# A change to a kernel

A Trainium2 kernel in Tile for eight cores. Each change is traced through the code before it is run; then its result is given, and at the end why.

## The reference

~~~python
import numpy as np
import jax
import jax.numpy as jnp
def _softmax(x, axis=-1):
    return jax.nn.softmax(x, axis=axis)
def _gelu(x):
    return jax.nn.gelu(x, approximate=True)
def _silu(x):
    return jax.nn.silu(x)
def _sigmoid(x):
    return jax.nn.sigmoid(x)
def _layernorm(x, axis=-1, eps=1e-05):
    m = jnp.mean(x, axis=axis, keepdims=True)
    v = jnp.var(x, axis=axis, keepdims=True)
    return (x - m) / jnp.sqrt(v + eps)
def _scatter_add(tgt, idx, src, axis=0):
    return tgt.at[idx].add(src)
def _segment_sum(src, seg, n):
    return jax.ops.segment_sum(src, seg, n)
kernel_name = 'mk_sandwich_d1_jaxref_r8_87afa9'
def setup_float32(seed: int=0):
    np.random.seed(seed)
    _w = jnp.asarray
    def _L0_attn_setup():
        import jax, jax.numpy as jnp
        import numpy as np
        from jax import lax
        D_MODEL = 128
        N_HEADS = 8
        D_HEAD = 64
        D_INNER = N_HEADS * D_HEAD
        B, T = (4, 512)
        LN_EPS = 1e-05
        NORM_EPS = 1e-12
        key = jax.random.key(0)
        ks = jax.random.split(key, 6)
        s_proj = (2.0 / (D_MODEL + D_INNER)) ** 0.5
        x = jax.random.normal(ks[0], (B, T, D_MODEL), jnp.float32)
        Wq = jax.random.normal(ks[1], (D_MODEL, D_INNER), jnp.float32) * s_proj
        Wk = jax.random.normal(ks[2], (D_MODEL, D_INNER), jnp.float32) * s_proj
        Wv = jax.random.normal(ks[3], (D_MODEL, D_INNER), jnp.float32) * s_proj
        Wa = jax.random.normal(ks[4], (D_MODEL, D_INNER), jnp.float32) * s_proj
        ba = jnp.full((D_INNER,), 3.0, jnp.float32)
        Wo = jax.random.normal(ks[5], (D_INNER, D_MODEL), jnp.float32) * s_proj
        gamma = jnp.ones((D_MODEL,), jnp.float32)
        beta = jnp.zeros((D_MODEL,), jnp.float32)
        return {'x': x, 'Wq': Wq, 'Wk': Wk, 'Wv': Wv, 'Wa': Wa, 'ba': ba, 'Wo': Wo, 'gamma': gamma, 'beta': beta}
    _L0_attn_in = _L0_attn_setup()
    def _L0_ffn_setup():
        import jax, jax.numpy as jnp
        import numpy as np
        B, S, D = (1, 256, 128)
        E, K, F = (8, 2, 176)
        NS = 2
        SCALE = 2.5
        def _swiglu_mlp(x, wg, wu, wd):
            return jax.nn.silu(x @ wg) * (x @ wu) @ wd
        key = jax.random.key(0)
        ks = jax.random.split(key, 8)
        s = 0.02
        return {'hidden_states': jax.random.normal(ks[0], (B, S, D), jnp.float32), 'gate_w': jax.random.normal(ks[1], (E, D), jnp.float32) * s, 'w_gate': jax.random.normal(ks[2], (E, D, F), jnp.float32) * s, 'w_up': jax.random.normal(ks[3], (E, D, F), jnp.float32) * s, 'w_down': jax.random.normal(ks[4], (E, F, D), jnp.float32) * s, 'sw_gate': jax.random.normal(ks[5], (D, F * NS), jnp.float32) * s, 'sw_up': jax.random.normal(ks[6], (D, F * NS), jnp.float32) * s, 'sw_down': jax.random.normal(ks[7], (F * NS, D), jnp.float32) * s}
    _L0_ffn_in = _L0_ffn_setup()
    _d = {'L0_attn_x': _L0_attn_in['x'], 'L0_attn_Wq': _L0_attn_in['Wq'], 'L0_attn_Wk': _L0_attn_in['Wk'], 'L0_attn_Wv': _L0_attn_in['Wv'], 'L0_attn_Wa': _L0_attn_in['Wa'], 'L0_attn_ba': _L0_attn_in['ba'], 'L0_attn_Wo': _L0_attn_in['Wo'], 'L0_attn_gamma': _L0_attn_in['gamma'], 'L0_attn_beta': _L0_attn_in['beta'], 'L0_ffn_gate_w': _L0_ffn_in['gate_w'], 'L0_ffn_w_gate': _L0_ffn_in['w_gate'], 'L0_ffn_w_up': _L0_ffn_in['w_up'], 'L0_ffn_w_down': _L0_ffn_in['w_down'], 'L0_ffn_sw_gate': _L0_ffn_in['sw_gate'], 'L0_ffn_sw_up': _L0_ffn_in['sw_up'], 'L0_ffn_sw_down': _L0_ffn_in['sw_down']}
    _x0 = _d['L0_attn_x']
    _d['L0_attn_x'] = jax.random.normal(jax.random.fold_in(jax.random.key(0), 1), (8, 1024, 128), dtype=_x0.dtype)
    del _x0
    return _d
def reference_float32(L0_attn_x, L0_attn_Wq, L0_attn_Wk, L0_attn_Wv, L0_attn_Wa, L0_attn_ba, L0_attn_Wo, L0_attn_gamma, L0_attn_beta, L0_ffn_gate_w, L0_ffn_w_gate, L0_ffn_w_up, L0_ffn_w_down, L0_ffn_sw_gate, L0_ffn_sw_up, L0_ffn_sw_down):
    def _L0_attn_ref(x, Wq, Wk, Wv, Wa, ba, Wo, gamma, beta):
        import jax, jax.numpy as jnp
        import numpy as np
        from jax import lax
        D_MODEL = 128
        N_HEADS = 8
        D_HEAD = 64
        D_INNER = N_HEADS * D_HEAD
        B, T = (4, 512)
        LN_EPS = 1e-05
        NORM_EPS = 1e-12
        Bx, Tx, _ = x.shape
        residual = x
        mu = jnp.mean(x, axis=-1, keepdims=True)
        var = jnp.var(x, axis=-1, keepdims=True)
        xn = (x - mu) / jnp.sqrt(var + LN_EPS) * gamma + beta
        def heads(y):
            return jnp.moveaxis(y.reshape(Bx, Tx, N_HEADS, D_HEAD), 1, 0)
        q = heads(xn @ Wq)
        k = heads(xn @ Wk)
        v = heads(xn @ Wv)
        alpha = jax.nn.sigmoid(heads(xn @ Wa + ba))
        knorm = jnp.linalg.norm(k, axis=-1, keepdims=True)
        k = k / jnp.maximum(knorm, NORM_EPS)
        def step(S, inp):
            q_t, k_t, v_t, a_t = inp
            S = a_t[..., None] * S + k_t[..., None] * v_t[..., None, :]
            o_t = jnp.einsum('bhji,bhj->bhi', S, q_t)
            return (S, o_t)
        S0 = jnp.zeros((Bx, N_HEADS, D_HEAD, D_HEAD), x.dtype)
        _, outs = lax.scan(step, S0, (q, k, v, alpha))
        out = jnp.moveaxis(outs, 0, 1).reshape(Bx, Tx, D_INNER) @ Wo
        return out + residual
    def _L0_ffn_ref(hidden_states, gate_w, w_gate, w_up, w_down, sw_gate, sw_up, sw_down):
        import jax, jax.numpy as jnp
        import numpy as np
        B, S, D = (1, 256, 128)
        E, K, F = (8, 2, 176)
        NS = 2
        SCALE = 2.5
        def _swiglu_mlp(x, wg, wu, wd):
            return jax.nn.silu(x @ wg) * (x @ wu) @ wd
        identity = hidden_states
        x = hidden_states.reshape(-1, hidden_states.shape[-1])
        T = x.shape[0]
        logits = x.astype(jnp.float32) @ gate_w.astype(jnp.float32).T
        scores = jax.nn.softmax(logits, axis=-1)
        topk_w, topk_i = jax.lax.top_k(scores, K)
        topk_w = topk_w / (topk_w.sum(-1, keepdims=True) + 1e-20) * SCALE
        combine = jnp.zeros((T, E), jnp.float32).at[jnp.arange(T)[:, None], topk_i].set(topk_w)
        g = jax.nn.silu(jnp.einsum('td,edf->etf', x, w_gate)) * jnp.einsum('td,edf->etf', x, w_up)
        expert_out = jnp.einsum('etf,efd->etd', g, w_down)
        y = jnp.einsum('te,etd->td', combine, expert_out).astype(x.dtype)
        y = y.reshape(identity.shape)
        return y + _swiglu_mlp(identity, sw_gate, sw_up, sw_down)
    x = L0_attn_x
    x = x + _layernorm(_L0_attn_ref(_layernorm(x, axis=-1), L0_attn_Wq, L0_attn_Wk, L0_attn_Wv, L0_attn_Wa, L0_attn_ba, L0_attn_Wo, L0_attn_gamma, L0_attn_beta), axis=-1)
    x = x + _layernorm(_L0_ffn_ref(_layernorm(x, axis=-1), L0_ffn_gate_w, L0_ffn_w_gate, L0_ffn_w_up, L0_ffn_w_down, L0_ffn_sw_gate, L0_ffn_sw_up, L0_ffn_sw_down), axis=-1)
    return x
_drawn_inputs = setup_float32
def setup_float32(seed=0):
    import zlib
    import numpy as np
    out = dict(_drawn_inputs(seed))
    spreads = {'L0_attn_ba': (3.0, 0.2), 'L0_attn_gamma': (1.0, 0.2), 'L0_attn_beta': (0.0, 0.1)}
    factors = {}
    for name, (base, spread) in spreads.items():
        noise = np.random.default_rng([zlib.crc32(name.encode()), seed]).standard_normal(out[name].shape)
        drawn = base * np.exp(spread * noise) if base else spread * noise
        out[name] = jnp.asarray(drawn.astype(out[name].dtype))
    for name, factor in factors.items():
        out[name] = (out[name] * factor).astype(out[name].dtype)
    return out
def setup_inputs():
    return {k: jnp.asarray(v).astype(jnp.bfloat16) for k, v in setup_float32(0).items()}
def reference(**inputs):
    out = reference_float32(**{k: v.astype(jnp.float32) for k, v in inputs.items()})
    return jax.tree.map(lambda v: v.astype(jnp.bfloat16), out)
~~~

## The kernel

This version passes the check below.

~~~python
from contextlib import ExitStack
import concourse.bass as bass
import concourse.tile as tile
from concourse import mybir
BF = mybir.dt.bfloat16
F32 = mybir.dt.float32
FH = mybir.dt.float16
ALU = mybir.AluOpType
ACT = mybir.ActivationFunctionType
AX = mybir.AxisListType
PE = mybir.EngineType.PE
T = 1024
D = 128
DH = 64
NC = 8
E = 8
LN_EPS = 1e-5
GROUP = [list(range(8))]
ROWS = [128, 128, 96] + [128] * 11
def input_shard_spec():
    return {"L0_attn_x": (("core_a", "core_b", "hbm"), None, None)}
def kernel(tc, ins, outs):
    nc = tc.nc
    out = outs[0]
    V, S, G, P = nc.vector, nc.scalar, nc.gpsimd, nc.tensor
    def bc(ap, shape):
        return ap.broadcast_to(shape)
    with (
        tc.sbuf_pool(name="const", bufs=1) as cst,
        tc.sbuf_pool(name="work", bufs=1) as wk,
        tc.psum_pool(name="ps", bufs=1) as ps,
        ExitStack() as stack,
    ):
        wide = [stack.enter_context(tc.psum_pool(name="wide", bufs=1))]
        def big(name, dtype=F32, shape=None):
            return wide[0].tile(shape or [128, 1024], dtype, name=name, tag="big", bufs=3)
        def single(name, tag, dtype=F32, shape=None):
            return wide[0].tile(shape or [128, 512], dtype, name=name, tag=tag, bufs=3 if tag == "g" else 2)
        def small(name, dtype=F32, shape=None):
            return ps.tile(shape or [128, 512], dtype, name=name, tag="small", bufs=2)
        x = cst.tile([128, NC, D], BF, name="x")
        gam = cst.tile([128, 1], BF, name="gam")
        bet = cst.tile([128, 1], BF, name="bet")
        wz = cst.tile([128, 512], BF, name="wz")
        bap = cst.tile([128, 512], BF, name="bap")
        ws = {n: cst.tile([128, 512], BF, name=n) for n in ("Wa", "Wk", "Wq", "Wv")}
        wo = cst.tile([128, 4, 128], BF, name="wo")
        gw = cst.tile([E, D], BF, name="gw")
        wg = cst.tile([128, 14, 128], BF, name="wg")
        wu = cst.tile([128, 14, 128], BF, name="wu")
        wd = cst.tile([128, 14, 128], BF, name="wd")
        def load_inputs():
            V.memset(wz[:], 0.0)
            V.memset(bap[:], 0.0)
            xsrc = ins["L0_attn_x"][0, :, :].rearrange("(h p c) d -> p h c d", h=2, p=128)
            nc.sync.dma_start(out=x[:, 0:4, :], in_=xsrc[:, 0, :, :])
            nc.scalar.dma_start(out=x[:, 4:8, :], in_=xsrc[:, 1, :, :])
            nc.sync.dma_start(out=gam[:], in_=ins["L0_attn_gamma"][:].unsqueeze(1))
            nc.sync.dma_start(out=bet[:], in_=ins["L0_attn_beta"][:].unsqueeze(1))
            nc.sync.dma_start(out=ws["Wa"][:], in_=ins["L0_attn_Wa"][:, :])
            nc.sync.dma_start(out=bap[0:1, :], in_=ins["L0_attn_ba"][:].unsqueeze(0))
            for n in ("Wk", "Wq", "Wv"):
                nc.sync.dma_start(out=ws[n][:], in_=ins["L0_attn_" + n][:, :])
            nc.sync.dma_start(out=wo[:], in_=ins["L0_attn_Wo"][:, :].rearrange("(h p) d -> p h d", p=128))
            nc.sync.dma_start(out=gw[:], in_=ins["L0_ffn_gate_w"][:, :])
        def load_ffn():
            sd = ins["L0_ffn_sw_down"]
            ed = ins["L0_ffn_w_down"].rearrange("e f d -> f e d")
            nc.sync.dma_start(out=wd[:, 0:2, :], in_=sd[0:256, :].rearrange("(a f) d -> f a d", a=2))
            nc.sync.dma_start(out=wd[0:96, 2, :], in_=sd[256:352, :])
            nc.sync.dma_start(out=wd[:, 3:11, :], in_=ed[0:128, :, :])
            for t in range(3):
                nc.sync.dma_start(out=wd[:, 11 + t, :], in_=ins["L0_ffn_w_down"][:, 128 + 16 * t:144 + 16 * t, :])
            for w, sn, en in ((wg, "sw_gate", "w_gate"), (wu, "sw_up", "w_up")):
                s_ = ins["L0_ffn_" + sn]
                e_ = ins["L0_ffn_" + en].rearrange("e d f -> d e f")
                nc.sync.dma_start(out=w[:, 0:2, :], in_=s_[:, 0:256].rearrange("d (a f) -> d a f", a=2))
                nc.sync.dma_start(out=w[:, 2, 0:96], in_=s_[:, 256:352])
                nc.sync.dma_start(out=w[:, 3:11, :], in_=e_[:, :, 0:128])
                for t in range(3):
                    nc.sync.dma_start(out=w[:, 11 + t, :].rearrange("d (e j) -> d e j", e=E), in_=e_[:, :, 128 + 16 * t:144 + 16 * t])
        ident = cst.tile([128, 128], BF, name="ident")
        idh = cst.tile([128, 128], FH, name="idh")
        nidh = cst.tile([128, 128], FH, name="nidh")
        tri = cst.tile([128, 128], BF, name="tri")
        trc = cst.tile([128, 128], BF, name="trc")
        row0 = cst.tile([128, 128], BF, name="row0")
        ones2 = cst.tile([128, 2], BF, name="ones2")
        mhalf = cst.tile([128, 8], F32, name="mhalf")
        epsc = cst.tile([128, 1], F32, name="epsc")
        gamf = cst.tile([128, 1], F32, name="gamf")
        betf = cst.tile([128, 1], F32, name="betf")
        def constants():
            G.memset(ident[:], 0.0)
            G.affine_select(out=ident[:], in_=ident[:], compare_op=ALU.not_equal, fill=1.0, base=0,
                            pattern=[[-1, 128]], channel_multiplier=1)
            G.memset(tri[:], 1.0)
            G.affine_select(out=tri[:], in_=tri[:], compare_op=ALU.is_ge, fill=0.0, base=0,
                            pattern=[[1, 128]], channel_multiplier=-1)
            V.memset(mhalf[:], -0.5)
            V.memset(ones2[:], 0.0)
            V.memset(ones2[0:64, 0:1], 1.0)
            V.memset(ones2[64:128, 1:2], 1.0)
            V.memset(row0[:], 0.0)
            V.memset(row0[0:1, :], 1.0)
            V.memset(epsc[:], LN_EPS)
            V.tensor_copy(idh[:], ident[:])
            V.tensor_scalar(out=nidh[:], in0=ident[:], scalar1=-0.5, scalar2=None, op0=ALU.mult)
        def late_constants():
            V.tensor_scalar(out=trc[:], in0=tri[:], scalar1=-0.5, scalar2=None, op0=ALU.add)
            for hp in range(4):
                V.memset(Dg[hp][:, 0:1], 0.0)
            G.memset(wd[96:128, 2, :], 0.0)
        st = wk.tile([128, NC, 6], F32, name="st")
        mv = wk.tile([128, NC, 2], F32, name="mv")
        ve = wk.tile([128, 2, NC], F32, name="ve")
        rs = wk.tile([128, 2, NC], F32, name="rs")
        xc = wk.tile([128, NC, D], F32, name="xc")
        z = wk.tile([128, NC, D], FH, name="z")
        xa = wk.tile([128, NC, D], FH, name="xa")
        xnT = wk.tile([128, T], FH, name="xnT")
        sp = wk.tile([128, NC, 512], BF, name="sp")
        Sl = [wk.tile([128, DH, 3], FH, name=f"Sl{hp}") for hp in range(4)]
        Su = [wk.tile([128, DH, 4], FH, name=f"Su{hp}") for hp in range(4)]
        oT = wk.tile([128, 4, T], FH, name="oT")
        ss = wk.tile([128, 3, NC], F32, name="ss")
        rr = wk.tile([128, 3, NC], F32, name="rr")
        x1c = wk.tile([128, NC, D], F32, name="x1c")
        x1 = wk.tile([128, NC, D], F32, name="x1")
        hb = wk.tile([128, NC, D], FH, name="hb")
        hT = wk.tile([128, T], FH, name="hT")
        junk = wk.tile([128, 128], F32, name="junk")
        cw = wk.tile([128, NC, E], BF, name="cw")
        cT = wk.tile([E, T], BF, name="cT")
        cd = nc.dram_tensor("cdram", [E, T], BF)
        cb = wk.tile([128, E, T], BF, name="cb")
        woc = cst.tile([128, 4, 128], FH, name="woc")
        wdc = cst.tile([128, 14, 128], BF, name="wdc")
        gwT = cst.tile([128, E], BF, name="gwT")
        PIECES = [(0, 0, 4), (1, 0, 2), (1, 2, 2)]
        res = [wk.tile([128, n, D], BF, name=f"res{k}") for k, (_, _, n) in enumerate(PIECES)]
        allr = [wk.tile([128, 8, n, D], BF, name=f"allr{k}") for k, (_, _, n) in enumerate(PIECES)]
        def ln_stats(c):
            V.bn_stats(out=st[:, c, :], in_=x[:, c, :])
        def ln_rs(a, n, on_act):
            sl = slice(a, a + n)
            for c in range(a, a + n):
                V.bn_aggr(out=mv[:, c, :], in_=st[:, c, :])
            V.tensor_scalar(out=ve[:, 0, sl], in0=mv[:, sl, 1], scalar1=1.0 + LN_EPS, scalar2=LN_EPS * LN_EPS,
                            op0=ALU.mult, op1=ALU.add)
            if on_act:
                S.activation(out=ve[:, 0, sl], in_=ve[:, 0, sl], func=ACT.Ln)
                S.activation(out=rs[:, 0, sl], in_=ve[:, 0, sl], func=ACT.Exp, scale=-0.5)
            else:
                G.tensor_tensor(out=rs[:, 0, sl], in0=ve[:, 0, sl], in1=mhalf[:, 0:n], op=ALU.pow)
        def ln_z(c, eng):
            eng.tensor_scalar(out=z[:, c, :], in0=x[:, c, :], scalar1=mv[:, c, 0:1], scalar2=rs[:, 0, c:c + 1],
                              op0=ALU.subtract, op1=ALU.mult)
        zp = {}
        def ln_t(c):
            if c % 2 == 0:
                zp[c // 2] = small("zp", FH, [128, 256])
            P.transpose(zp[c // 2][:, (c % 2) * 128:(c % 2 + 1) * 128], z[:, c, :], idh[:])
        def ln_evac(h, j, on_act):
            o = xnT[:, h * 512:(h + 1) * 512].rearrange("d (p c) -> d c p", c=4)[:, 2 * j:2 * j + 2, :]
            i = zp[2 * h + j][:].rearrange("d (c p) -> d c p", c=2)
            if on_act:
                S.activation(out=o, in_=i, func=ACT.Identity, scale=gamf[:], bias=betf[:])
            else:
                V.tensor_scalar(out=o, in0=i, scalar1=gamf[:], scalar2=betf[:], op0=ALU.mult, op1=ALU.add)
        def gates(c):
            ap_ = big("aps", shape=[128, 2, 512])
            for i in range(2):
                P.matmul(ap_[:, i, :], xnT[:, (c + i) * 128:(c + i + 1) * 128], ws["Wa"][:], start=True, stop=False)
                P.matmul(ap_[:, i, :], row0[:], bap[:], start=False, stop=True)
            S.activation(out=sp[:, c:c + 2, :], in_=ap_[:], func=ACT.Softplus, scale=-1.0)
        def proj_half(t, w, hp, i):
            P.matmul(t[:, i * 512:(i + 1) * 512], ws[w][:, hp * 128:(hp + 1) * 128], xnT[:, i * 512:(i + 1) * 512],
                     start=True, stop=True)
        def proj(w, hp, name):
            t = big(name)
            for i in range(2):
                proj_half(t, w, hp, i)
            return t
        sq01 = [wk.tile([128, T], BF, name=f"sq{hp}", tag="sq", bufs=4) for hp in range(2)]
        sq23 = wk.tile([128, 2, T], BF, name="sq23", tag="ek", bufs=2)
        sq = [sq01[0][:], sq01[1][:], sq23[:, 0, :], sq23[:, 1, :]]
        def ksquare(hp, kp, eng):
            kc = wk.tile([128, T], BF, name="kc", tag="ktT", bufs=2)
            V.tensor_copy(kc[:], kp[:])
            eng.tensor_tensor(out=sq[hp], in0=kc[:], in1=kc[:], op=ALU.mult)
        kc0 = wk.tile([128, T], BF, name="kc", tag="ktT", bufs=2)
        def ksquare_half(i):
            t, c = small("knh"), slice(i * 512, (i + 1) * 512)
            P.matmul(t[:], ws["Wk"][:, 0:128], xnT[:, c], start=True, stop=True)
            V.tensor_copy(kc0[:, c], t[:])
            V.tensor_tensor(out=sq01[0][:, c], in0=kc0[:, c], in1=kc0[:, c], op=ALU.mult)
        def ksquare23_mm(i):
            t = big("kn", shape=[128, 2, 512])
            for j in range(2):
                P.matmul(t[:, j, :], ws["Wk"][:, (2 + j) * 128:(3 + j) * 128], xnT[:, i * 512:(i + 1) * 512], start=True, stop=True)
            return t
        def ksquare23(i, t, on_act):
            if on_act:
                S.activation(out=sq23[:, :, i * 512:(i + 1) * 512], in_=t[:], func=ACT.Square)
            else:
                kc = wk.tile([128, 2, 512], BF, name="kc", tag="ktT", bufs=2)
                V.tensor_copy(kc[:], t[:])
                G.tensor_tensor(out=sq23[:, :, i * 512:(i + 1) * 512], in0=kc[:], in1=kc[:], op=ALU.mult)
        lnr = {}
        nps = {}
        def norms_mm(hps):
            np_ = small("nps")[:, 0:16 * len(hps)].rearrange("p (c n) -> p c n", c=NC)
            nps[hps[0]] = np_
            for j, hp in enumerate(hps):
                for c in range(NC):
                    P.matmul(np_[:, c, 2 * j:2 * j + 2], sq[hp][:, c * 128:(c + 1) * 128], ones2[:], start=True, stop=True,
                             skip_group_check=True)
        def norms_ln(hps):
            nrm = wk.tile([128, NC, 2 * len(hps)], F32, name=f"nrm{hps[0]}")
            ln = wk.tile([128, NC, 2 * len(hps)], FH, name=f"lnr{hps[0]}")
            V.tensor_scalar(out=nrm[:], in0=nps[hps[0]], scalar1=1e-24, scalar2=None, op0=ALU.max)
            S.activation(out=ln[:], in_=nrm[:], func=ACT.Ln)
            for j, hp in enumerate(hps):
                lnr[hp] = ln[:, :, 2 * j:2 * j + 2]
        qt = [wk.tile([128, T], BF, name=f"qt{hp}") for hp in range(4)]
        kt = [wk.tile([128, T], BF, name=f"kt{hp}") for hp in range(4)]
        vv = [wk.tile([128, NC, 2, DH], FH, name=f"v{hp}") for hp in range(4)]
        Dg = [wk.tile([128, NC], F32, name=f"Dg{hp}") for hp in range(4)]
        l1s, lbs, eqs, eks, kTs = {}, {}, {}, {}, {}
        def decay_sum(hp):
            l1s[hp] = big("l1")
            for c in range(NC):
                P.matmul(l1s[hp][:, c * 128:(c + 1) * 128], sp[:, c, hp * 128:(hp + 1) * 128], trc[:], start=(c % 4 == 0), stop=False,
                         skip_group_check=True)
        def norm_spread(hp, eng):
            lbs[hp] = wk.tile([128, NC, 2, DH], FH, name="lb", tag="sq", bufs=4)
            eng.tensor_copy(lbs[hp][:], bc(lnr[hp].unsqueeze(3), [128, NC, 2, DH]))
        def decay_q(hp):
            eqs[hp] = wk.tile([128, T], F32, name="eq", bufs=2)
            S.activation(out=eqs[hp][:], in_=l1s[hp][:], func=ACT.Exp, scale=-1.0)
        def decay_acc(hp):
            for c in range(NC):
                P.matmul(l1s[hp][:, c * 128:(c + 1) * 128], lbs[hp][:, c, :, :], nidh[:], start=False, stop=True,
                         skip_group_check=True)
        def decay_k(hp):
            eks[hp] = wk.tile([128, T], F32, name="ek", bufs=2)
            S.activation(out=eks[hp][:], in_=l1s[hp][:], func=ACT.Exp)
        def chunk_decay(hp):
            G.tensor_tensor(out=Dg[hp][:, 1:NC], in0=eqs[hp][:, 127:T - 128:128], in1=eqs[hp][:, 255:T:128], op=ALU.mult)
        qps = {}
        def q_mm(hp):
            qps[hp] = proj("Wq", hp, "qp")
        def q_dve(hp):
            V.tensor_tensor(out=qt[hp][:], in0=qps[hp][:], in1=eqs[hp][:], op=ALU.mult)
        kps = {}
        def k_mm(hp):
            kps[hp] = proj("Wk", hp, "kp")
        def k_dve(hp):
            V.tensor_tensor(out=kt[hp][:], in0=kps[hp][:], in1=eks[hp][:], op=ALU.mult)
        def vproj(hp):
            hs = slice(hp * 128, (hp + 1) * 128)
            vp = big("vp", shape=[128, NC, 2, DH])
            for c in range(NC):
                P.matmul(vp[:, c, :, :], xnT[:, c * 128:(c + 1) * 128], ws["Wv"][:, hs], start=True, stop=True)
            S.activation(out=vv[hp][:], in_=vp[:], func=ACT.Copy)
        tps = {}
        def ktrans(hp):
            ktrans_mm(hp)
            ktrans_copy(hp)
        def ktrans_mm(hp):
            tp = small("tp", BF, [128, NC, 128])
            for c in range(NC):
                P.transpose(tp[:, c, :], kt[hp][:, c * 128:(c + 1) * 128], ident[:])
            tps[hp] = tp
        def ktrans_copy(hp):
            tp = tps[hp]
            kTs[hp] = wk.tile([128, NC, 128], BF, name="ktT", tag="ktT", bufs=2)
            S.activation(out=kTs[hp][:], in_=tp[:], func=ACT.Copy)
        Dbs = {}
        def spread_decay(hp):
            Dbs[hp] = wk.tile([128, DH, NC - 1], F32, name="Db", bufs=4)
            G.tensor_copy(Dbs[hp][:], bc(Dg[hp][:, 0:NC - 1].unsqueeze(1), [128, DH, NC - 1]))
        ups = {}
        def states(hp):
            up = small("up", shape=[128, DH, NC - 1])
            for c in range(NC - 1):
                for e in range(2):
                    P.matmul(up[64 * e:64 * e + 64, :, c], kTs[hp][:, c, 64 * e:64 * e + 64], vv[hp][:, c, e, :],
                             start=True, stop=True, skip_group_check=True)
            ups[hp] = up
        def states_scan(hp):
            Db, up = Dbs[hp], ups[hp]
            Sh = wk.tile([128, DH, NC - 1], F32, name="Sh", bufs=2)
            V.tensor_tensor_scan(out=Sh[:].rearrange("p i c -> p (i c)"), data0=Db[:].rearrange("p i c -> p (i c)"),
                                 data1=up[:].rearrange("p i c -> p (i c)"), initial=0.0, op0=ALU.mult, op1=ALU.add)
            for t, a, b in ((Sl, 0, 3), (Su, 3, 7)):
                eng = V if hp == 3 and a == 0 else G
                eng.tensor_tensor(out=t[hp][:], in0=Sh[:, :, a:b],
                                  in1=bc(Dg[hp][:, a + 1:b + 1].unsqueeze(1), [128, DH, b - a]), op=ALU.mult)
        Ats = {}
        def scores(hp, h, pool_mask=False):
            sc = big("sc", shape=[128, 2, 4, 128])
            for i in range(4):
                c = 4 * h + i
                for e in range(2):
                    P.matmul(sc[:, e, i, :], kt[hp][64 * e:64 * e + 64, c * 128:(c + 1) * 128],
                             qt[hp][64 * e:64 * e + 64, c * 128:(c + 1) * 128], start=True, stop=True)
            At = wk.tile([128, 2, 4, 128], FH, name="At", bufs=5)
            Ats[hp, h] = At
            a8, s8 = At[:].rearrange("p e c t -> p (e c) t"), sc[:].rearrange("p e c t -> p (e c) t")
            if pool_mask:
                Af = wk.tile([128, 8, 128], F32, name="Af", tag=("ek" if hp == 2 else "eq"), bufs=2)
                S.activation(out=Af[:], in_=s8, func=ACT.Copy)
                G.affine_select(out=a8, in_=Af[:], compare_op=ALU.is_ge, fill=0.0, base=0, pattern=[[0, 8], [1, 128]],
                                channel_multiplier=-1)
            else:
                V.tensor_tensor(out=a8, in0=s8, in1=bc(tri[:].unsqueeze(1), [128, 8, 128]), op=ALU.mult)
        ops_ = {}
        def outputs(hp, h, alloc=None):
            op_, At = (alloc or small)("op", shape=[128, 4, 128]), Ats[hp, h]
            op_ = op_ if alloc else op_[:]
            ops_[hp, h] = op_
            first = [True, True]
            for i in range(4):
                c = 4 * h + i
                for e in range(2):
                    P.matmul(op_[64 * e:64 * e + 64, i, :], vv[hp][:, c, e, :], At[:, e, i, :],
                             start=first[e], stop=(c == 0), skip_group_check=True)
                    first[e] = False
            for c in range(max(1, 4 * h), 4 * h + 4):
                for e in range(2):
                    sb = Sl[hp][64 * e:64 * e + 64, :, c - 1] if c < 4 else Su[hp][64 * e:64 * e + 64, :, c - 4]
                    P.matmul(op_[64 * e:64 * e + 64, c % 4, :], sb,
                             qt[hp][64 * e:64 * e + 64, c * 128:(c + 1) * 128],
                             start=False, stop=True, skip_group_check=True)
        def out_copy(hp, h):
            S.activation(out=oT[:, hp, h * 512:(h + 1) * 512], in_=ops_[hp, h], func=ACT.Copy)
        wm = wk.tile([128, 18], F32, name="wm")
        def row_means(src, a, b, o):
            V.tensor_reduce(out=wm[:, o + a:o + b], in_=src[:, a:b, :], axis=AX.X, op=ALU.add)
        tsum = wk.tile([128, 10, 64], F32, name="tsum")
        def row_means_pool():
            G.tensor_tensor(out=tsum[:], in0=wd[:, 4:14, 0:64], in1=wd[:, 4:14, 64:128], op=ALU.add)
            w = 32
            while w > 1:
                G.tensor_tensor(out=tsum[:, :, 0:w], in0=tsum[:, :, 0:w], in1=tsum[:, :, w:2 * w], op=ALU.add)
                w //= 2
            G.tensor_tensor(out=wm[:, 8:18].unsqueeze(2), in0=tsum[:, :, 0:1], in1=tsum[:, :, 1:2], op=ALU.add)
        def center(dst, src, a, b, o):
            G.tensor_scalar(out=wm[:, o + a:o + b], in0=wm[:, o + a:o + b], scalar1=1.0 / D, scalar2=None, op0=ALU.mult)
            G.tensor_tensor(out=dst[:, a:b, :], in0=src[:, a:b, :], in1=bc(wm[:, o + a:o + b].unsqueeze(2), [128, b - a, 128]),
                            op=ALU.subtract)
        def residuals():
            G.tensor_scalar(out=ve[:, 1, :], in0=mv[:, :, 1], scalar1=LN_EPS, scalar2=None, op0=ALU.add)
            G.tensor_scalar(out=va[:], in0=mv[:, :, 1], scalar1=1.0 + LN_EPS, scalar2=None, op0=ALU.add)
            G.tensor_tensor(out=xc[:], in0=x[:], in1=bc(mv[:, :, 0:1], [128, NC, D]), op=ALU.subtract)
        def residual_rs():
            S.activation(out=ve[:, 1, :], in_=ve[:, 1, :], func=ACT.Ln)
            S.activation(out=rs[:, 1, :], in_=ve[:, 1, :], func=ACT.Exp, scale=-0.5)
        def residual_xa():
            G.tensor_tensor(out=xa[:], in0=xc[:], in1=bc(rs[:, 1, :].unsqueeze(2), [128, NC, D]), op=ALU.mult)
        def rsq(k, h, on_act, a=0, n=4):
            sl = slice(4 * h + a, 4 * h + a + n)
            if on_act:
                S.activation(out=ss[:, k, sl], in_=ss[:, k, sl], func=ACT.Ln, bias=epsc[:])
                S.activation(out=rr[:, k, sl], in_=ss[:, k, sl], func=ACT.Exp, scale=-0.5)
            else:
                G.tensor_scalar(out=ss[:, k, sl], in0=ss[:, k, sl], scalar1=LN_EPS, scalar2=None, op0=ALU.add)
                G.tensor_tensor(out=rr[:, k, sl], in0=ss[:, k, sl], in1=mhalf[:, 0:n], op=ALU.pow)
        def mean_sq(k, c, src):
            S.activation(out=junk[:], in_=src, func=ACT.Square, scale=float(D) ** -0.5, accum_out=ss[:, k, c:c + 1])
        rps, ms = {}, {}
        def rp(h, i):
            return rps[h, i // 2][:, i % 2, :]
        def mid_wo(h, hps, blocks=range(4)):
            for i in blocks:
                if 0 in hps and i % 2 == 0:
                    if h == 1 and i == 2:
                        rps[h, 1] = wide[0].tile([128, 2, 128], F32, name="rpb", tag="y", bufs=1)
                    else:
                        rps[h, i // 2] = (big if h == 0 and i == 2 else small)("rp", shape=[128, 2, 128])
                if 0 in hps:
                    P.matmul(rp(h, i), idh[:], xa[:, 4 * h + i, :], start=(i % 2 == 0), stop=False, skip_group_check=True)
            for hp in hps:
                for i in blocks:
                    P.matmul(rp(h, i), oT[:, hp, h * 512 + i:(h + 1) * 512:4], woc[:, hp, :], start=False, stop=(hp == 3),
                             skip_group_check=True)
        dots = wk.tile([128, NC], F32, name="dots")
        jd = wk.tile([128, 128], F32, name="jd")
        va = wk.tile([128, NC], F32, name="va")
        r1 = wk.tile([128, NC], F32, name="r1")
        def mid_sq(h, i):
            mean_sq(0, 4 * h + i, rp(h, i))
        def mid_dot(h, i):
            c = 4 * h + i
            V.tensor_tensor_reduce(out=jd[:], in0=rp(h, i), in1=xc[:, c, :], scale=2.0 / D, scalar=0.0,
                                   op0=ALU.mult, op1=ALU.add, accum_out=dots[:, c:c + 1])
        def mid_sums(h, p=0, q=4):
            for a, b in ((0, 2), (1, 3), (2, 0), (3, 1))[p:q]:
                mid_sq(h, a)
                mid_dot(h, b)
        def mid_q(h, eng):
            sl = slice(4 * h, 4 * h + 4)
            if eng is V:
                V.scalar_tensor_tensor(out=dots[:, sl], in0=rr[:, 0, sl], scalar=-LN_EPS, in1=dots[:, sl], op0=ALU.mult, op1=ALU.add)
                mid_x1(h, 0)
                V.tensor_tensor(out=dots[:, sl], in0=dots[:, sl], in1=rr[:, 0, sl], op=ALU.mult)
                mid_x1(h, 1)
                V.tensor_tensor(out=dots[:, sl], in0=dots[:, sl], in1=va[:, sl], op=ALU.add)
                S.activation(out=ss[:, 1, sl], in_=dots[:, sl], func=ACT.Ln)
                S.activation(out=rr[:, 1, sl], in_=ss[:, 1, sl], func=ACT.Exp, scale=-0.5)
                mid_x1(h, 2)
                mid_x1(h, 3)
            else:
                G.tensor_scalar(out=r1[:, sl], in0=rr[:, 0, sl], scalar1=-LN_EPS, scalar2=None, op0=ALU.mult)
                G.tensor_tensor(out=dots[:, sl], in0=r1[:, sl], in1=dots[:, sl], op=ALU.add)
                G.tensor_tensor(out=dots[:, sl], in0=dots[:, sl], in1=rr[:, 0, sl], op=ALU.mult)
                G.tensor_tensor(out=dots[:, sl], in0=dots[:, sl], in1=va[:, sl], op=ALU.add)
                G.tensor_tensor(out=rr[:, 1, sl], in0=dots[:, sl], in1=mhalf[:, 0:4], op=ALU.pow)
        def mid_x1(h, i):
            c = 4 * h + i
            V.scalar_tensor_tensor(out=x1c[:, c, :], in0=rp(h, i), scalar=rr[:, 0, c:c + 1], in1=xc[:, c, :],
                                   op0=ALU.mult, op1=ALU.add)
        hps_ = {}
        def mid_hb(h, i, on_act):
            c = 4 * h + i
            if on_act:
                S.activation(out=hb[:, c, :], in_=x1c[:, c, :], func=ACT.Copy, scale=rr[:, 1, c:c + 1])
            else:
                V.tensor_scalar(out=hb[:, c, :], in0=x1c[:, c, :], scalar1=rr[:, 1, c:c + 1], scalar2=None, op0=ALU.mult)
        def mid_t(h, i):
            if h not in hps_:
                hps_[h] = small("hp", FH, [128, 512])
            P.transpose(hps_[h][:, i * 128:(i + 1) * 128], hb[:, 4 * h + i, :], idh[:])
        def mid_ht(h, on_act):
            if on_act:
                S.activation(out=hT[:, h * 512:(h + 1) * 512], in_=hps_[h][:], func=ACT.Copy)
            else:
                V.tensor_copy(hT[:, h * 512:(h + 1) * 512], hps_[h][:])
        def mid_res(h):
            sl = slice(4 * h, 4 * h + 4)
            G.tensor_tensor(out=x1[:, sl, :], in0=x1c[:, sl, :], in1=bc(mv[:, sl, 0:1], [128, 4, D]), op=ALU.add)
        def mid_logits(h):
            ms[h] = small("lp")
            lp = ms[h][:, 0:32].rearrange("p (c e) -> p c e", c=4)
            for i in range(4):
                P.matmul(lp[:, i, :], hT[:, h * 512 + i * 128:h * 512 + (i + 1) * 128], gwT[:], start=True, stop=True,
                         skip_group_check=True)
        us, mks, xes = {}, {}, {}
        def new_xe(h, e):
            xes[h, e] = wk.tile([128, 512], BF, name="xe", bufs=10)
            return xes[h, e]
        def mid_route(h):
            sl = slice(4 * h, 4 * h + 4)
            lp = ms[h][:, 0:32].rearrange("p (c e) -> p c e", c=4)
            m8 = wk.tile([128, 4, 8], F32, name=f"m8_{h}")
            for i in range(4):
                V.max(out=m8[:, i, :], in_=lp[:, i, :])
            sm = wk.tile([128, 4, 1], F32, name=f"sm{h}")
            u = wk.tile([128, 4, E], F32, name=f"u{h}")
            mk = wk.tile([128, 4, E], F32, name=f"mk{h}")
            V.tensor_tensor(out=sm[:], in0=m8[:, :, 0:1], in1=m8[:, :, 1:2], op=ALU.add)
            V.scalar_tensor_tensor(out=u[:], in0=lp, scalar=-2.0, in1=bc(sm[:], [128, 4, E]), op0=ALU.mult, op1=ALU.add)
            V.tensor_tensor(out=mk[:], in0=lp, in1=bc(m8[:, :, 1:2], [128, 4, E]), op=ALU.is_ge)
            V.tensor_scalar(out=mk[:], in0=mk[:], scalar1=1.25, scalar2=None, op0=ALU.mult)
            us[h], mks[h] = u, mk
        def mid_route2(h):
            sl = slice(4 * h, 4 * h + 4)
            u, mk = us[h], mks[h]
            S.activation(out=u[:], in_=u[:], func=ACT.Tanh, scale=-0.5)
            V.scalar_tensor_tensor(out=cw[:, sl, :], in0=u[:], scalar=1.0, in1=mk[:], op0=ALU.add, op1=ALU.mult)
        def spread_cw(h, e):
            t = single("cbp", "u" if e == 1 else "g", shape=[128, 4, 128])
            for i in range(4):
                P.matmul(t[:, i, :], bc(cw[:, 4 * h + i, e:e + 1], [128, 128]), ident[:], start=True, stop=True)
            return t
        def copy_cw(h, e, t):
            S.activation(out=cb[:, e, h * 512:(h + 1) * 512].rearrange("p (i t) -> p i t", i=4), in_=t[:], func=ACT.Copy)
        def scale_x_direct(h, e, t):
            V.tensor_tensor(out=new_xe(h, e)[:].rearrange("p (i t) -> p i t", i=4),
                            in0=hT[:, h * 512:(h + 1) * 512].rearrange("p (i t) -> p i t", i=4), in1=t[:], op=ALU.mult)
        cbp = {}
        def mid_cast(h, on_act, parts):
            ts = slice(h * 512, (h + 1) * 512)
            cp = ms[h][0:E, 128:384].bitcast(BF)
            for i in range(4):
                P.transpose(cp[:, i * 128:(i + 1) * 128], cw[:, 4 * h + i, :], ident[:])
            if on_act:
                S.activation(out=cT[:, ts], in_=cp, func=ACT.Copy)
            else:
                V.tensor_copy(cT[:, ts], cp)
            nc.sync.dma_start(out=cd[:, ts], in_=cT[:, ts])
            for a, b in parts:
                if a is None:
                    cbp[h] = wk.tile([128, 512], BF, name="cbp", bufs=2)
                    nc.sync.dma_start(out=cbp[h][:], in_=cd[:, ts].unsqueeze(1).broadcast_to([E, 16, 512]))
                else:
                    nc.sync.dma_start(out=cb[:, a:b, ts], in_=cd[a:b, ts].unsqueeze(0).broadcast_to([128, b - a, 512]))
        yps, hhs = {}, {}
        def ffn_begin(h):
            if h == 0:
                yps[0] = small("yp", shape=[128, 4, 128])
        def yp(h, i):
            return yps[0][:, i, :] if h == 0 else yps[1][i // 2][:, i % 2, :]
        def res_at(h, i):
            return res[0][:, i, :] if h == 0 else res[1 + i // 2][:, i % 2, :]
        def scale_x(h, e, eng):
            ts = slice(h * 512, (h + 1) * 512)
            eng.tensor_tensor(out=new_xe(h, e)[:], in0=hT[:, ts], in1=cb[:, e, ts], op=ALU.mult)
        def ffn_gate(h, f, a=0, w=512, mid=None):
            ts = slice(h * 512 + a, h * 512 + a + w)
            n = ROWS[f]
            sg = wk.tile([128, 512], BF, name="sgp" if f >= 11 else "sg", bufs=3 if f >= 11 else 5)
            g = single("g", "g")
            P.matmul(g[0:n, 0:w], wg[:, f, 0:n], hT[:, ts], start=True, stop=True)
            if mid:
                mid()
            S.activation(out=sg[0:n, 0:w], in_=g[0:n, 0:w], func=ACT.Silu)
            return sg
        def scale_g(sg, h):
            G.tensor_tensor(out=sg[:], in0=sg[:], in1=cbp[h][:], op=ALU.mult)
        def ffn_lin(h, f, a=0, w=512):
            ts = slice(h * 512 + a, h * 512 + a + w)
            n = ROWS[f]
            u = single("u", "g" if h == 1 and f in (8, 10) else "u")
            x_ = xes[h, f - 3][:, a:a + w] if 3 <= f < 11 else hT[:, ts]
            P.matmul(u[0:n, 0:w], wu[:, f, 0:n], x_, start=True, stop=True)
            return u
        def ffn_mul(h, f, sg, u, a=0, w=512):
            n = ROWS[f]
            hh = wk.tile([128, 512], BF, name="hh", bufs=4)
            if h == 1 and (f >= 11 or f >= 7 and a == 0):
                ub = wk.tile([128, 512], BF, name="ub", bufs=2)
                S.activation(out=ub[:, 0:w], in_=u[:, 0:w], func=ACT.Copy)
                u = ub
            V.tensor_tensor(out=hh[0:n, 0:w], in0=u[0:n, 0:w], in1=sg[0:n, 0:w], op=ALU.mult)
            hhs[h, f, a] = hh
        def ffn_up(h, f, a=0, w=512):
            sg = ffn_gate(h, f, a, w)
            ffn_mul(h, f, sg, ffn_lin(h, f, a, w), a, w)
        def ffn_down(h, f, a=0, w=512):
            n = ROWS[f]
            for i in range(w // 128):
                P.matmul(yp(h, a // 128 + i), hhs[h, f, a][0:n, i * 128:(i + 1) * 128], wdc[0:n, f, :],
                         start=(f == 0 and (i == 0 or (h == 1 and i == 2))), stop=(f == (13 if h == 0 else 10)), skip_group_check=True)
        def ffn_ss(h, i):
            mean_sq(2, 4 * h + i, yp(h, i))
        def ffn_res(h, i):
            c = 4 * h + i
            V.scalar_tensor_tensor(out=res_at(h, i), in0=yp(h, i), scalar=rr[:, 2, c:c + 1], in1=x1[:, c, :],
                                   op0=ALU.mult, op1=ALU.add)
        with tc.manual_schedule():
            load_inputs()
            S.preload_act_table_set("natural_log_exp_and_others")
            constants()
            sink = big("sink")
            def warm(n):
                for _ in range(n):
                    P.matmul(sink[:, 0:512], wz[:, 0:128], wz[:], start=True, stop=True)
            warm(9)
            for c in range(4):
                ln_stats(c)
            ln_rs(0, 4, True)
            S.preload_act_table_set("softplus")
            ln_stats(4)
            ln_stats(5)
            for c in range(4):
                ln_z(c, V)
                ln_t(c)
            V.tensor_copy(gamf[:], gam[:])
            V.tensor_copy(betf[:], bet[:])
            ln_evac(0, 0, False)
            ln_evac(0, 1, True)
            warm(3)
            ln_rs(4, 2, False)
            ln_stats(6)
            ln_stats(7)
            ln_rs(6, 2, False)
            gates(0)
            for c in (4, 5):
                ln_z(c, V)
                ln_t(c)
            gates(2)
            for c in (6, 7):
                ln_z(c, V)
                ln_t(c)
            ln_evac(1, 0, False)
            ln_evac(1, 1, False)
            kp0 = ksquare23_mm(0)
            ksquare_half(0)
            late_constants()
            residuals()
            load_ffn()
            row_means_pool()
            ksquare23(0, kp0, True)
            gates(4)
            gt = small("gt", BF, [128, E])
            P.transpose(gt[:], gw[:], ident[0:E, 0:E])
            V.tensor_copy(gwT[:], gt[:])
            row_means(wo, 0, 4, 0)
            gates(6)
            ksquare_half(1)
            kn1 = proj("Wk", 1, "kn")
            decay_sum(0)
            norms_mm([0])
            kp1 = ksquare23_mm(1)
            S.preload_act_table_set("natural_log_exp_and_others")
            norms_ln([0])
            norm_spread(0, G)
            decay_q(0)
            ksquare(1, kn1, V)
            ksquare23(1, kp1, True)
            q_mm(0)
            norms_mm([1])
            norms_ln([1])
            norm_spread(1, G)
            center(wdc, wd, 5, 14, 4)
            q_dve(0)
            decay_acc(0)
            decay_k(0)
            k_mm(0)
            k_dve(0)
            decay_sum(1)
            decay_q(1)
            chunk_decay(0)
            spread_decay(0)
            chunk_decay(1)
            vproj(0)
            row_means(wd, 0, 4, 4)
            decay_acc(1)
            decay_k(1)
            q_mm(1)
            ktrans_mm(0)
            q_dve(1)
            k_mm(1)
            norms_mm([2, 3])
            norms_ln([2, 3])
            norm_spread(2, G)
            norm_spread(3, G)
            spread_decay(1)
            ktrans_copy(0)
            k_dve(1)
            scores(0, 0)
            for i in range(1, 4):
                if i < 3:
                    decay_sum(i + 1)
                    decay_q(i + 1)
                    chunk_decay(i + 1)
                if i == 1:
                    residual_rs()
                if i == 3:
                    ktrans(3)
                    scores(3, 0)
                states(i - 1)
                states_scan(i - 1)
                vproj(i)
                if i < 3:
                    decay_acc(i + 1)
                    decay_k(i + 1)
                    q_mm(i + 1)
                    q_dve(i + 1)
                    k_mm(i + 1)
                if i >= 2:
                    outputs(i - 2, 0)
                    out_copy(i - 2, 0)
                if i < 3:
                    spread_decay(i + 1)
                if i == 1:
                    residual_xa()
                if i == 2:
                    center(woc, wo, 0, 4, 0)
                    center(wdc, wd, 0, 5, 4)
                if i < 3:
                    ktrans(i)
                    k_dve(i + 1)
                    scores(i, 0)
            scores(1, 1, True)
            states(3)
            states_scan(3)
            outputs(2, 0)
            out_copy(2, 0)
            scores(2, 1, True)
            scores(3, 1, True)
            mid_wo(0, [0, 1, 2], (0, 1))
            scores(0, 1)
            outputs(3, 0)
            out_copy(3, 0)
            mid_wo(0, [0, 1, 2], (2, 3))
            mid_wo(0, [3])
            mid_sums(0)
            rsq(0, 0, True)
            outputs(0, 1)
            out_copy(0, 1)
            op11 = big("op", shape=[128, 4, 128])
            outputs(1, 1, lambda name, shape: op11[:])
            out_copy(1, 1)
            op21 = big("op", shape=[128, 4, 128])
            outputs(2, 1, lambda name, shape: op21[:])
            mid_q(0, V)
            out_copy(2, 1)
            outputs(3, 1)
            out_copy(3, 1)
            S.preload_act_table_set("silu_and_others")
            hps_[0] = small("hp", FH, [128, 512])
            def warm_t(n):
                for _ in range(n):
                    P.transpose(hps_[0][:, 384:512], idh[:], idh[:])
            warm_t(10)
            for i in range(4):
                mid_hb(0, i, False)
                mid_t(0, i)
            mid_ht(0, False)
            mid_res(0)
            mid_logits(0)
            stack.close()
            wide[0] = stack.enter_context(tc.psum_pool(name="ffn", bufs=1, reuse_waits="tile"))
            ffn_begin(0)
            sg = ffn_gate(0, 0)
            u = ffn_lin(0, 0)
            mid_route(0)
            mid_route2(0)
            ffn_mul(0, 0, sg, u)
            ffn_up(0, 1)
            mid_wo(1, [0, 1, 2, 3], (2, 3))
            mid_cast(0, True, [(4, 5), (5, 6), (6, 8), (None, None)])
            t0, t1 = spread_cw(0, 0), spread_cw(0, 1)
            scale_x_direct(0, 0, t0)
            scale_x_direct(0, 1, t1)
            ffn_up(0, 2)
            t2 = spread_cw(0, 2)
            copy_cw(0, 2, t2)
            sg = ffn_gate(0, 3)
            u = ffn_lin(0, 3)
            t3 = spread_cw(0, 3)
            copy_cw(0, 3, t3)
            scale_x(0, 2, V)
            scale_x(0, 3, G)
            ffn_mul(0, 3, sg, u)
            mid_wo(1, [0, 1, 2, 3], (0, 1))
            mid_sums(1, 0, 2)
            ffn_down(0, 0)
            tiles = [(0, f, 0, 512) for f in (0, 1, 2, 3, 4, 5, 6, 7, 8, 11, 9, 12, 10, 13)]
            tiles += [(1, f, 0, 512) for f in (0, 1, 2, 3, 4, 5, 6, 11, 12, 13)]
            tiles += [(1, f, a, 256) for a in (0, 256) for f in (7, 8, 9, 10)]
            todo, gated = {}, {}
            def at(n, fn, *args):
                todo.setdefault(n, []).append((fn, args))
            mids = {8: [(mid_route2, (1,))]}
            at(2, scale_x, 0, 4, V)
            at(1, mid_sums, 1, 2, 4)
            at(1, rsq, 0, 1, False)
            at(1, mid_q, 1, G)
            at(2, scale_x, 0, 5, V)
            for i in range(4):
                at(3 + i // 2, mid_x1, 1, i)
                at(5 + i // 2, mid_hb, 1, i, True)
            at(7, mid_logits, 1)
            at(7, mid_route, 1)
            at(8, mid_res, 1)
            at(9, mid_cast, 1, True, [(2, 4), (None, None), (4, 8)])
            def direct1(e):
                scale_x_direct(1, e, spread_cw(1, e))
            def gate_packed(h, f):
                gated[h, f, 0, 512] = ffn_gate(h, f)
            def gate_wide(h, f):
                sg = ffn_gate(h, f)
                for a in (0, 256):
                    gated[h, f, a, 256] = sg[:, a:a + 256]
            for f in range(7, 11):
                at(11 + f, gate_wide, 1, f)
            def scale_packed(h, f):
                scale_g(gated[h, f, 0, 512], h)
            at(9, direct1, 0)
            at(12, gate_packed, 1, 11)
            at(10, direct1, 1)
            at(15, gate_packed, 1, 12)
            at(16, gate_packed, 1, 13)
            at(16, scale_packed, 1, 12)
            at(16, scale_packed, 1, 13)
            at(16, scale_x, 1, 7, G)
            for n, f in ((3, 11), (4, 12), (7, 13)):
                at(n, gate_packed, 0, f)
                at(n, scale_packed, 0, f)
                if f == 11:
                    at(3, scale_x, 0, 6, G)
                    at(4, scale_x, 0, 7, G)
            at(14, scale_x, 1, 2, V)
            at(14, scale_x, 1, 3, G)
            for e, n in ((4, 18), (5, 19), (6, 20)):
                at(n, scale_x, 1, e, V)
            for i in range(4):
                at(14, ffn_ss, 0, i)
                at(17, ffn_res, 0, i)
            at(14, rsq, 2, 0, False)
            at(14, scale_packed, 1, 11)
            for i in range(2):
                at(28 + i, ffn_ss, 1, i)
                at(30, ffn_res, 1, i)
            at(29, rsq, 2, 1, False, 0, 2)
            last = len(tiles) - 1
            lins = {}
            def mid_h1(n):
                lins[tiles[n + 2]] = ffn_lin(*tiles[n + 2])
                for i in range(4):
                    mid_t(1, i)
                mid_ht(1, True)
            for n in range(1, last + 1):
                if n == 7:
                    gated[tiles[10]] = ffn_gate(*tiles[10], mid=lambda: mid_h1(n))
                elif n + 3 <= last and tiles[n + 3][3] == 512 and tiles[n + 3] not in gated:
                    gated[tiles[n + 3]] = ffn_gate(*tiles[n + 3])
                for m in [n + 2] if n < 20 else [n + 2, n + 3] if n == 20 else [n + 3]:
                    if not 4 <= m <= last:
                        continue
                    t = tiles[m]
                    u = lins.get(t) or ffn_lin(*t)
                    for fn, args in mids.get(n, []):
                        fn(*args)
                    ffn_mul(t[0], t[1], gated[t], u, *t[2:])
                if n == 13:
                    yps[1] = [small("yp1", shape=[128, 2, 128]), wide[0].tile([128, 2, 128], F32, name="yp2", tag="y", bufs=1)]
                ffn_down(*tiles[n])
                for fn, args in todo.get(n, []):
                    fn(*args)
            for i in (2, 3):
                ffn_ss(1, i)
            rsq(2, 1, False, 2, 2)
            for i in (2, 3):
                ffn_res(1, i)
        with tc.collective(replica_groups=GROUP, shared_outs=[a[:] for a in allr], sems=len(PIECES)) as cc:
            for k in range(len(PIECES)):
                inc = cc.remote_dma_broadcast_einops(allr[k][:], res[k][:], remote_sem=cc.sems[k], repeat="R p c d -> S p R c d")
                cc.wait_inc(cc.sems[k], inc, acquire=[allr[k][:]])
        for k, (h, a, n) in enumerate(PIECES):
            dst = out[:, h * 512:(h + 1) * 512, :].rearrange("r (p c) d -> p r c d", c=4)
            for q in range(2):
                (nc.sync, nc.scalar if k == len(PIECES) - 1 else nc.sync)[q].dma_start(out=dst[:, 4 * q:4 * q + 4, a:a + n, :], in_=allr[k][:, 4 * q:4 * q + 4, :, :])
~~~

## The check

Each version is built for the chip and then run in the instruction-level simulator with its race detector on. The run must end, and the outputs must be finite and agree with the reference within bounds. A version can fail by a data race, a semaphore race, a deadlock, NaN or inf, wrong values, a read of memory that it has not written, or a refusal by the build. The simulator fills memory that was never written with NaN and refuses most reads of bytes that still belong to an earlier tile. Tile gives a tile its slot at its first write; tiles of one tag take their slots in the order in which the code first writes them, while other ready work may be reordered; a deadlock over slots is found when the kernel is built.

## Change 1, to the kernel above

~~~diff
--- before.py
+++ after.py
@@ -267,16 +267,19 @@
         tps = {}
         def ktrans(hp):
             ktrans_mm(hp)
-            ktrans_copy(hp)
+            ktrans_copy(hp, hp < 3)
         def ktrans_mm(hp):
             tp = small("tp", BF, [128, NC, 128])
             for c in range(NC):
                 P.transpose(tp[:, c, :], kt[hp][:, c * 128:(c + 1) * 128], ident[:])
             tps[hp] = tp
-        def ktrans_copy(hp):
+        def ktrans_copy(hp, on_dve=False):
             tp = tps[hp]
             kTs[hp] = wk.tile([128, NC, 128], BF, name="ktT", tag="ktT", bufs=2)
-            S.activation(out=kTs[hp][:], in_=tp[:], func=ACT.Copy)
+            if on_dve:
+                V.tensor_copy(kTs[hp][:], tp[:])
+            else:
+                S.activation(out=kTs[hp][:], in_=tp[:], func=ACT.Copy)
         Dbs = {}
         def spread_decay(hp):
             Dbs[hp] = wk.tile([128, DH, NC - 1], F32, name="Db", bufs=4)
@@ -310,9 +313,8 @@
             Ats[hp, h] = At
             a8, s8 = At[:].rearrange("p e c t -> p (e c) t"), sc[:].rearrange("p e c t -> p (e c) t")
             if pool_mask:
-                Af = wk.tile([128, 8, 128], F32, name="Af", tag=("ek" if hp == 2 else "eq"), bufs=2)
-                S.activation(out=Af[:], in_=s8, func=ACT.Copy)
-                G.affine_select(out=a8, in_=Af[:], compare_op=ALU.is_ge, fill=0.0, base=0, pattern=[[0, 8], [1, 128]],
+                S.activation(out=a8, in_=s8, func=ACT.Copy)
+                G.affine_select(out=a8, in_=a8, compare_op=ALU.is_ge, fill=0.0, base=0, pattern=[[0, 8], [1, 128]],
                                 channel_multiplier=-1)
             else:
                 V.tensor_tensor(out=a8, in0=s8, in1=bc(tri[:].unsqueeze(1), [128, 8, 128]), op=ALU.mult)
@@ -674,7 +676,7 @@
                 if i < 3:
                     ktrans(i)
                     k_dve(i + 1)
-                    scores(i, 0)
+                    scores(i, 0, True)
             scores(1, 1, True)
             states(3)
             states_scan(3)
~~~

### Trace

1. The diff, hunk by hunk.
 - `ktrans` passes `hp < 3` to `ktrans_copy`.
 - `ktrans_copy` gains `on_dve=False`. With it set, `V.tensor_copy` moves PSUM `tp` (tag "small", BF) to `kTs[hp]` (tag "ktT", 2 slots).
 - In `scores`, the F32 tile `Af` (tags "ek"/"eq") goes. `S.activation` writes PSUM scores straight into `At` (FH, tag "At", 5 slots), and `G.affine_select` then works in place on it.
 - In the `i` loop, `scores(i, 0)` becomes `scores(i, 0, True)` for i = 1, 2.

2. Which copies move to VectorE? `ktrans(hp)` is called in the loop for i = 1, 2, and as `ktrans(3)`. Head pair 0 uses `ktrans_mm(0)` and a bare `ktrans_copy(0)`, so `on_dve` is False there. `3 < 3` is False too, so only pairs 1 and 2 move. Source and destination are both BF [128, 8, 128], 2048 bytes per partition. A bf16 read from PSUM and a bf16 write to SBUF are legal for VectorE.

3. Can the moved copy close a slot cycle?
 - `kTs[0]` and `kTs[1]` hold the two "ktT" slots after the earlier `kc` tiles. `kTs[2]` is written in trip i = 2, and needs `kTs[0]` released by `states(0)`, which TensorE issued in trip 1.
 - On VectorE the copy precedes `k_dve(i + 1)`. It waits for the transposes of `kt[i]`, whose writer `k_dve(i)` stands earlier in VectorE's own stream.
 - `k_mm(i + 1)` stands earlier on TensorE, so the following `k_dve` has its input. No edge points backward.

4. Does dropping `Af` alter the "eq" and "ek" tags harmfully? It was the last use of those tags: `Af` for (1,1) and (3,1) on "eq", and for (2,1) on "ek". The tiles `eqs` and `eks` keep their order, and two demands for slots vanish. No later tile was relying on these writes; only the select read `Af`.

5. Can `At` with five slots stall? First-write order remains (0,0), (1,0), (2,0), (3,0), (1,1), (2,1), (3,1), (0,1). The sixth, (2,1), needs (0,0), released by `outputs(0, 0)` in trip i = 2. The seventh needs (1,0), released by `outputs(1, 0)` in trip 3. The eighth needs (2,0), and `outputs(2, 0)` precedes `scores(0, 1)`. All releases come first.

6. Does GpSimd's new work block its producers?
 - Trip 1 leaves GpSimd with `chunk_decay(2)`, the two `states_scan` products, `spread_decay(2)`, `residual_xa`, then the new select on `At[1,0]`. That select needs only the ScalarE copy, which needs `scores` matmuls already issued.
 - In trip 2 come `chunk_decay(3)`, the two `states_scan` products, `spread_decay(3)`, both `center` calls, then the select on `At[2,0]`. `outputs(1, 0)` in trip 3 waits for the first select, with nothing in return.
 - GpSimd touches only SBUF, as the Trainium skill's PSUM page requires.

7. Is the in-place select ordered and legal? ScalarE writes `a8`, GpSimd reads and rewrites the same elements with the same access pattern, and TensorE then reads `At`. Tile tracks each of these accesses through the tile itself. `constants()` also selects in place on `ident` and `tri`, each element going to its own address. Ordering is closed by the shared tile.

8. What values does ScalarE write to `At` before the mask? `FH` is float16, whose largest finite value is 65504. The score for key s and query t is a sum over 64 channels of q·k·exp(l1_s − l1_t):
 - `decay_q` uses `scale=-1.0` on `l1`, and `decay_k` uses +`l1` after `decay_acc` adds −0.5·ln(norm²).
 - `sp` is `Softplus` of the negated gate logit, so it is positive, and `trc` = tri − 0.5. Thus l1 rises through a chunk by nearly the whole sum of 128 `sp` values.
 - For s ≤ t (kept), the factor is at most 1. For s > t (masked), it grows up to exp of that sum.

9. How large is that sum with the drawn inputs? `L0_attn_ba` is 3·exp(0.2·noise), and the logit's other part has standard deviation about sqrt(2/640)·sqrt(128) ≈ 0.63.
 - A typical channel, ba = 3: softplus(−3) ≈ 0.049, averaging about 0.058, sum about 7.5, factor about 1800.
 - A low channel, ba = 2 (noise about −2, a few of 64 to 128): softplus(−2) ≈ 0.127, averaging about 0.145, sum about 18.6, factor about 1e8.
 - q is about 0.6 and normalised k about 1/8, so that channel contributes on the order of 1e6 to 1e7 at s = 127, t = 0. That far exceeds 65504.

 Among the 384 channels of pairs 1 to 3, some twenty have ba this low, so the overflow does not rest on one unlucky draw.

10. Was this covered before? Formerly `Af` was F32, holding 1e7 without loss, and `affine_select` converted only after writing 0.0 in the upper triangle. The VectorE path also multiplies by `tri` before narrowing, and ScalarE computes in FP32 internally per the Trainium skill. Now the narrowing to float16 comes before the mask, so the copy stores inf in the masked half of `At`.

11. Does the select remove it afterwards? `affine_select` replaces failing positions with `fill=0.0`; if it is a true selection the final `At` is finite, and kept entries stay small. The intermediate tile has nevertheless held inf. If the mask were formed by a product, inf·0 would give NaN. The Trainium skill does not say how the select treats inf, nor that float16 writes saturate.

12. Weighing. Slots, queue order, dtypes and the moved copy all close. What remains is inf in `At[1,0]`, written by the ScalarE copy in trip i = 1, on every schedule with these inputs. It arises on the way, before any output is formed. The forecast is a non-finite value, with a remaining chance of passing if only final outputs are judged and the select discards inf cleanly.

Verdict before the run: it produces NaN or inf (chance of passing: 17 in 100).

### Result

The version produced NaN or inf.

~~~text
concourse.bass_interp.WorkerFailure: Worker process crashed during simulation: 1 (exit code 1), 2 (exit code 1), 3 (exit code 1), 4 (exit code 1), 5 (exit code 1), 6 (exit code 1), 7 (exit code 1), 8 (exit code 1)
Worker 1 raised bass_rust.NonfiniteError: At_611 has 7463 nonfinite elements, 5.693817138671875%
(The other workers' errors are in this exception's `raised`, and on stderr.)
~~~

## Trying a fix

Step 10 found this fault. `At_611` is the float16 tile that the ScalarE copy fills before the mask, and 7463 of its 131072 elements (5.69 %) are nonfinite on worker 1. A repair must mask in F32 first; restoring `Af` does so at every `pool_mask` call.

~~~diff
--- before.py
+++ after.py
@@ -314,6 +314,7 @@
             a8, s8 = At[:].rearrange("p e c t -> p (e c) t"), sc[:].rearrange("p e c t -> p (e c) t")
             if pool_mask:
-                S.activation(out=a8, in_=s8, func=ACT.Copy)
-                G.affine_select(out=a8, in_=a8, compare_op=ALU.is_ge, fill=0.0, base=0, pattern=[[0, 8], [1, 128]],
+                Af = wk.tile([128, 8, 128], F32, name="Af", tag=("ek" if hp == 2 else "eq"), bufs=2)
+                S.activation(out=Af[:], in_=s8, func=ACT.Copy)
+                G.affine_select(out=a8, in_=Af[:], compare_op=ALU.is_ge, fill=0.0, base=0, pattern=[[0, 8], [1, 128]],
                                 channel_multiplier=-1)
             else:
~~~

Large masked scores stay finite in F32, and `At` receives 0.0 in their place. The new risk is two extra tiles on "eq" and "ek". `Af` of (1,0) needs only `eqs[1]` released, and `eqs[3]` can follow `q_dve(2)` and `chunk_decay(2)`; `Af` of (2,0) needs `eks[2]`, read by `k_dve(2)` in trip 1. All releases come earlier, and each `Af` is 4096 bytes, as those slots are. A pass is likely. Chance of passing: 93 in 100.

The patched version passed the check.

The run confirms that masking from an F32 tile ends the fault; the patched version was not run on a chip. The patch cures the fault. It gives up the change's removal of `Af` and keeps the VectorE copies and the extra pool masks. "A repair must mask in F32 first" is too strong: a bfloat16 `At` would also have the range, untested. "Two extra tiles" counts against the original kernel; the failing version gains five.

## Why change 1 failed

The rule that decides the case comes from the message: a tile can be refused for the non-finite elements it holds, even one that is no output of the kernel. Before the change every path applied the mask before narrowing.

On a chip only the checker objects, provided the select discards masked values, since the overflow lies in entries that `fill=0.0` replaces; not run.

The trace in hindsight. The forecast was right, and steps 8 to 10 decided it.

Step 4 is false in "two demands for slots vanish": three `Af` tiles go, for (1,1) and (3,1) on "eq" and (2,1) on "ek".

Step 9 is false in "some twenty have ba this low": ba ≤ 2 needs noise near −2.03 or below, about 2.1 percent, so about eight of 384 channels. The overflow still follows.

Step 10 is false in "writing 0.0 in the upper triangle": a score tile has key s on the partitions and query t along the columns, and the select keeps t ≥ s, so the zeros go into the lower triangle, s > t.

Step 11 left open whether float16 writes saturate, and step 12 whether only final outputs are judged. For the simulator the failing run settles that the narrowing did not saturate and that a non-finite intermediate tile can be refused. The message does not name the instruction that stored the values, but the patched version, which differs from the failing one only in the staging through `Af`, passed. How the select treats inf remains unsettled.

To carry over. When a change drops an F32 staging tile ahead of a causal mask, bound the scores in the masked half against the narrower dtype's largest value, because the decay factor that is at most 1 on kept entries grows on masked ones.
